# A change to a kernel

A Trainium2 kernel in raw Bass. Each change is traced through the code before it is run; then its result is given, and at the end why.

## The inputs

The reference program's inputs, by name, type and shape:

~~~text
L0_attn_x: float32 [2, 4096, 512]
L0_attn_time_maa_x: float32 [512]
L0_attn_time_maa: float32 [4, 1, 1, 512]
L0_attn_maa_w1: float32 [128, 512]
L0_attn_maa_w2: float32 [4, 32, 512]
L0_attn_decay_w1: float32 [64, 512]
L0_attn_decay_w2: float32 [64, 512]
L0_attn_aaa_w1: float32 [16, 512]
L0_attn_aaa_w2: float32 [16, 512]
L0_attn_kkk_w1: float32 [16, 512]
L0_attn_kkk_w2: float32 [16, 512]
L0_attn_gate_w1: float32 [128, 512]
L0_attn_gate_w2: float32 [128, 512]
L0_attn_ma_w1: float32 [16, 512]
L0_attn_ma_w2: float32 [16, 512]
L0_attn_mk_w1: float32 [16, 512]
L0_attn_mk_w2: float32 [16, 512]
L0_attn_time_decay: float32 [512]
L0_attn_time_faaaa: float32 [512]
L0_attn_time_aaaaa: float32 [512]
L0_attn_time_misc_a: float32 [512]
L0_attn_time_misc_k: float32 [512]
L0_attn_Wr: float32 [512, 512]
L0_attn_Wk: float32 [512, 512]
L0_attn_Wv: float32 [512, 512]
L0_attn_Wo: float32 [512, 512]
L0_attn_ln_w: float32 [512]
L0_attn_ln_b: float32 [512]
L0_ffn_weight_q: int8 [512, 512]
L0_ffn_weight_scale: float32 [512]
L0_ffn_bias: float32 [512]
~~~

## The kernel

This version passes the check below. Parts that the changes do not touch are left out, as marked.

~~~python
from contextlib import ExitStack
import concourse.bass as bass
from concourse import mybir
F32 = mybir.dt.float32
BF16 = mybir.dt.bfloat16
I32 = mybir.dt.int32
ALU = mybir.AluOpType
ACT = mybir.ActivationFunctionType
AX = mybir.AxisListType
P = 128
HS = 32
CHUNK = 32
HALF = CHUNK // 2
TB = 64
# ... lines 15 to 17 left out
KK_FLOOR = 1e-24
SIG_FLOOR = 2.0 ** -60
SS_SCALE = 2.0 ** 20
# ... lines 21 to 24 left out
def count(i, per_tile, k):
    return i * per_tile + k
def rwkv_ffn_kernel(nc, a, out):
    B, T, C = a["x"].shape
    KB = C // P
    QH = P // HS
    NC = TB // CHUNK
    G = KB * B * NC
    GS = KB * B
    TOK = B * TB
    W = KB * TOK
    NT = T // TB
    assert TOK == P and W == 512 and C % P == 0
    with ExitStack() as ctx:
        def sb(name, shape, dt=F32):
            return ctx.enter_context(nc.sbuf_tensor(name, shape, dt))
        def sem(name):
            return ctx.enter_context(nc.semaphore(name))
# ... lines 43 to 53 left out
        maa_x, faaaa, ln_w, ln_b = (sb(n, [P, KB]) for n in ("maa_x", "faaaa", "ln_w", "ln_b"))
        maa = sb("maa", [P, 4, KB])
        ffn_scale, ffn_bias = sb("ffn_scale", [P, C]), sb("ffn_bias", [P, C])
# ... lines 57 to 66 stand in the diff
        mask_cross_T = sb("mask_cross_T", [P, CHUNK])
        mask_half = sb("mask_half", [P, CHUNK])
        ident_half = sb("ident_half", [P, HALF])
        chunk_reset = sb("chunk_reset", [P, W], BF16)
        one_row = sb("one_row", [P, 1])
        minus_half = sb("minus_half", [P, 1])
        gn_eps = sb("gn_eps", [P, 1])
        ss_shift = sb("ss_shift", [P, 1])
        xin = sb("xin", [P, C])
        bn1, mv1, rs1 = sb("bn1", [P, 6]), sb("mv1", [P, 2]), sb("rs1", [P, 2])
        xn = sb("xn", [P, C])
        xT = sb("xT", [P, KB, B, TB + 1])
        xx = sb("xx", [P, KB, B, TB])
        mix = sb("mix", [P, KB, B, TB])
        lo = sb("lo", [P, TOK])
        XWA, XK, XV, XRG = range(4)
        xm = [sb(f"xm_{n}", [P, KB, B, TB]) for n in ("wa", "k", "v", "rg")]
        hid = [sb(f"hid_{n}", [P, TOK]) for n in ("wa", "k", "g")]
# ... lines 85 to 87 left out
        cum = sb("cum", [P, W])
        ga, gma, gmk = sb("ga", [P, W]), sb("gma", [P, W]), sb("gmk", [P, W])
        kraw, kk, sq, rn = (sb(n, [P, W]) for n in ("kraw", "kk", "sq", "rn"))
# ... lines 91 to 96 stand in the diff
        spare = w_ffn_int[:].rearrange("p k n two -> p (k n two)").bitcast(F32)
        spare_used = [0]
        def in_spare(groups):
            lo_, hi_ = spare_used[0], spare_used[0] + groups * HS
            assert hi_ <= KB * C * 2
            spare_used[0] = hi_
            return spare[:, lo_:hi_].rearrange("p (g t) -> p g t", t=HS)
# ... lines 104 to 111 stand in the diff
        et = in_spare(G)
        pt = in_spare(G)
        pw = sb("pw", [P, G, 2, HALF])
        px = pm[:, :, 0, :]
        tx = sb("tx", [P, G, CHUNK])
        rhs_sb = sb("rhs_sb", [P, GS, HS])
        u_sb = sb("u_sb", [P, GS, HS])
        state = [sb(f"state{n}", [P, GS, HS]) for n in range(2)]
        s_old = in_spare(GS)
        s_new = in_spare(GS)
        r_raw = in_spare(G)
        gate = sb("gate", [P, W])
# ... lines 124 to 129 stand in the diff
        qs = sb("qs", [P, 3])
        q_bf = sb("q_bf", [P, C], BF16)
        qT = sb("qT", [P, KB, TOK], BF16)
        x2b = sb("x2b", [P, C])
        o_sb = sb("o_sb", [P, C])
# ... lines 135 to 167 stand in the diff
        plain_loads = [
            (t[:], a[n].rearrange("(k p) n -> p k n", p=P)) for t, n in (
# ... lines 170 to 204 left out
        GH, SH = G // 2, GS // 2
# ... lines 206 to 227 left out
        STEPS = 2 * NC
        @block.sync
        def _(sp):
# ... lines 231 to 263 left out
            sp.wait_ge(stored, 32 * NT)
        @block.gpsimd
        def _(pool):
            steps = [0]
            def then(ins):
                steps[0] += 1
                ins.then_inc(pool_const, 1)
                pool.wait_ge(pool_const, steps[0])
            pool.memset(w_maa2[:], 0.0).then_inc(zeroed, 1)
            pool.memset(w_hwa[:], 0.0).then_inc(zeroed, 1)
# ... lines 274 to 280 stand in the diff
            then(pool.memset(minus_half[:], -0.5))
            then(pool.memset(gn_eps[:], GN_EPS))
            then(pool.memset(ss_shift[:], 0.5 * LN_SS_SCALE))
            then(pool.memset(one_row[ONE_ROW:ONE_ROW + 1, :], 1.0))
            then(pool.memset(chunk_reset[:].rearrange("p (g t) -> p g t", t=CHUNK)[:, :, 0:1], 0.0))
            def keep(t, base, per_row, per_col, compare=ALU.is_ge, fill=0.0):
                then(pool.affine_select(out=t, in_=t, compare_op=compare, fill=fill, base=base,
                                        pattern=[[per_col, t.shape[1]]], channel_multiplier=per_row))
            keep(ident[:], 0, 1, -1, ALU.not_equal, 1.0)
# ... lines 290 to 296 stand in the diff
                keep(mask_b[q, 0, :], -1, -1, 1)
                keep(mask_b[q, 0, HALF:], -HALF, 1, 0)
# ... lines 299 to 307 left out
            def mul(out_, in0, in1):
                return nc.gpsimd.tensor_tensor(out_, in0, in1, ALU.mult)
            def add(out_, in0, in1):
# ... lines 311 to 330 left out
            def score_parts(m, h):
# ... lines 332 to 337 left out
                add(pw[:, g, 1, :], pw[:, g, 0, :],
                    ident_half[:].unsqueeze(1).to_broadcast([P, GH, HALF])).then_inc(g_t0, 1)
            def cross_part(m, h):
                g = half(h)
                mul(et[:, g], mt[:, g], mask_cross_T[:].unsqueeze(1).to_broadcast([P, GH, CHUNK])).then_inc(g_et, 1)
            def enter(m):
                pool.wait_ge(v_pl, count(m, 1, 1))
                pl = plast[:].unsqueeze(2).to_broadcast([P, G, CHUNK])
                pool.wait_ge(v_k, count(m, 1, 1))
                mul(kl, kt[:], pl).then_inc(g_kl, 1)
                mul(bl, bt[:], pl).then_inc(g_bl, 1)
# ... lines 349 to 354 stand in the diff
                pl = plast[:].rearrange("p (g c) -> p g c", c=NC)[:, s, c:c + 1].to_broadcast([P, SH, HS])
                mul(s_old[:, s], state[c % 2][:, s], pl).then_inc(g_sold, 1)
            def add_bonus(n):
                pool.wait_ge(v_z2, count(n, 1, 1))
                add(yc[:], yc[:], rkv[:]).then_inc(g_z3, 1)
            def norm2_rstd(n):
                pool.wait_ge(v_st2, count(n, 3, 3))
                nc.gpsimd.tensor_tensor(rs2[:, 1:2], rs2[:, 0:1], minus_half[:], ALU.pow).then_inc(g_rs2, 1)
            def residual_bias(n):
                add(x2b[:], xres[:], ffn_bias[:]).then_inc(g_x2b, 1)
# ... lines 365 to 368 left out
            def tile_step(i, mix=True, project=True, solve=True, finish=True):
# ... lines 370 to 375 left out
                if solve:
# ... lines 377 to 379 left out
                    for h in range(2):
                        decayed_state(m, 0, h)
# ... lines 382 to 389 stand in the diff
                    mixed_inputs(j, XWA, XK)
                if finish:
# ... lines 392 to 414 left out
        def _(act):
            def run(out_, in_, func, **kw):
                return nc.scalar.activation(out_, in_, func, **kw)
# ... lines 418 to 425 left out
            def low_rank(i):
                act.wait_ge(p_lo, count(i, 1, 1))
                run(lo[:], fb[1][:, 0:TOK], ACT.Tanh).then_inc(a_lo, 1)
# ... lines 429 to 433 left out
            def gate_hidden(i):
                act.wait_ge(p_hg, count(i, 1, 1))
                run(hid[2][:], fb[1][:, 0:TOK], ACT.Tanh).then_inc(a_hg, 1)
            def keys(i):
                act.wait_ge(p_k, count(i, 1, 1))
                act.wait_ge(g_k4, count(i, 1, 0))
                run(kraw[:], fb[0][:], ACT.Copy).then_inc(a_k, 1)
            def decay_gate(i):
                act.wait_ge(p_z, count(i, 1, 1))
                run(z[:], fb[2][:], ACT.Copy).then_inc(a_z, 1)
# ... lines 444 to 449 stand in the diff
                act.wait_ge(v_b, count(i, 1, 0))
                run(ga[:], fb[0][:], ACT.Sigmoid).then_inc(a_a, 1)
            def ma_gate(i):
                act.wait_ge(p_ma, count(i, 1, 1))
                run(gma[:], fb[1][:], ACT.Sigmoid).then_inc(a_ma, 1)
            def mk_gate(i):
                act.wait_ge(p_mk, count(i, 1, 1))
                run(gmk[:], fb[0][:], ACT.Sigmoid).then_inc(a_mk, 1)
            def log_sigmoid(i):
                act.wait_ge(v_sigc, count(i, 1, 1))
# ... lines 460 to 469 stand in the diff
                act.wait_ge(v_pl, count(i, 1, 0))
                run(pdec[:, :, 1:], cum_c, ACT.Exp, scale=DECAY_SCALE).then_inc(a_p, 1)
            def key_decay(i):
                act.wait_ge(v_wm, count(i, 1, 1))
                run(z[:], z[:], ACT.Exp).then_inc(a_ew, 1)
            def queries(i):
                act.wait_ge(p_r, count(i, 1, 1))
                act.wait_ge(v_q, count(i, 1, 0))
# ... lines 478 to 484 stand in the diff
                run(pw[:, half(h), 0, :], stacked_pairs(rb[h])[:, :, 0, :], ACT.Copy).then_inc(done, 1)
            def power1(m, h):
                act.wait_ge(p_p1, count(m, 2, h + 1))
                act.wait_ge(g_t0, count(m, 2, h + 1))
                run(pw[:, half(h), 0, :], stacked(rb[h]), ACT.Copy).then_inc(a_p1, 1)
            def cross(m, h):
                act.wait_ge(p_et, count(m, 2, h + 1))
                run(mt[:, half(h), 0:HALF], stacked(rb[h], 1), ACT.Copy).then_inc(a_et, 1)
            def solution(m, c, h):
                act.wait_ge(p_u, count(m, STEPS, step(c, h)))
# ... lines 495 to 517 stand in the diff
                    ACT.Copy).then_inc(a_qT, 1)
# ... lines 519 to 536 stand in the diff
                if project:
                    log_sigmoid(i)
                if solve:
                    power(m, 0, p_p2, a_p2)
                    power(m, 1, p_p2, a_p2)
# ... lines 542 to 593 left out
        def _(dve):
            V = nc.vector
            def tt(out_, in0, in1, op):
                return V.tensor_tensor(out_, in0, in1, op)
            def by_chunk(t):
                return t[:].rearrange("p (g t) -> p g t", t=CHUNK)
# ... lines 600 to 612 left out
            def shift_mix(i):
# ... lines 614 to 616 left out
                for k in range(KB):
                    ins = V.scalar_tensor_tensor(mix[:, k], xx[:, k], maa_x[:, k:k + 1], xT[:, k, :, 1:],
                                                 ALU.mult, ALU.add)
                ins.then_inc(v_mix, 1)
            def mixed_inputs(i, first, last):
                for n in range(first, last + 1):
# ... lines 623 to 625 left out
                    for k in range(KB):
                        ins = V.scalar_tensor_tensor(
                            xm[n][:, k], bank[:, k * TOK:(k + 1) * TOK].rearrange("p (b t) -> p b t", b=B),
                            maa[:, g, k:k + 1], xx[:, k], ALU.add, ALU.mult)
                    ins.then_inc(v_xm, 1)
            def removal_keys(i):
                dve.wait_ge(p_kkk, count(i, 1, 1))
                dve.wait_ge(a_k, count(i, 1, 1))
                tt(kk[:], fb[1][:], kraw[:], ALU.add).then_inc(v_kk, 1)
            def decay_sums(i):
                dve.wait_ge(a_sig, count(i, 1, 1))
# ... lines 637 to 644 stand in the diff
                V.scalar_tensor_tensor(kmod[:], gma[:], -1.0, ga[:], ALU.add, ALU.mult).then_inc(v_k1, 1)
            def key_decay(i):
                dve.wait_ge(a_lnsig, count(i, 1, 1))
                tt(z[:], z[:], lnsig[:], ALU.min).then_inc(v_w, 1)
                dve.wait_ge(v_w, count(i, 1, 1))
                dve.wait_ge(a_mk, count(i, 1, 1))
# ... lines 651 to 657 stand in the diff
                dve.wait_ge(a_pinv, count(i, 1, 1))
                V.scalar_tensor_tensor(bt[:], by_chunk(ga), -1.0, by_chunk(pinv), ALU.mult,
                                       ALU.mult).then_inc(v_b, 1)
                dve.wait_ge(g_k4, count(i, 1, 1))
                tt(kt[:], by_chunk(kmod), by_chunk(pinv), ALU.mult).then_inc(v_k, 1)
            def decayed(i):
                dve.wait_ge(v_kkn, count(i, 1, 1))
                dve.wait_ge(a_p, count(i, 1, 1))
                dve.wait_ge(p_rhs, count(i, STEPS, 0))
                tt(aq[:, :, 0, :], by_chunk(kk), pdec[:, :, 0:CHUNK], ALU.mult).then_inc(v_a, 1)
                dve.wait_ge(a_r, count(i, 1, 1))
                tt(aq[:, :, 1, :], r_raw, pdec[:, :, 1:], ALU.mult).then_inc(v_q, 1)
            def enter(m):
                dve.wait_ge(a_p, count(m, 1, 1))
# ... lines 672 to 679 stand in the diff
                dve.wait_ge(g_bl, count(m, 1, 1))
                V.transpose(pm[:, :, 2, :], bl).then_inc(v_blT, 1)
            def masked(out_, bank, mask):
                return tt(out_.rearrange("p g j t -> p g (j t)"),
                          bank[:].rearrange("p (g j) -> p g j", j=2 * CHUNK),
                          mask[:].rearrange("p j t -> p (j t)").unsqueeze(1).to_broadcast([P, GH, 2 * CHUNK]),
                          ALU.mult)
            def scores_b(m, h):
                dve.wait_ge(p_sb, count(m, 2, h + 1))
# ... lines 689 to 713 left out
            def inverse(m, h):
                dve.wait_ge(p_t, count(m, 2, h + 1))
                tt(tx[:, half(h), HALF:], stacked(rb[h]), tx[:, half(h), HALF:], ALU.add).then_inc(v_t, 1)
            def right_hand_sides(m, c, h):
                dve.wait_ge(p_rhs, count(m, STEPS, step(c, h)))
                V.transpose(rhs_sb[:, step_half(h)], step_part(step_bank(c, h), RHS)).then_inc(v_rhs, 1)
            def update_state(m, c, h):
                s = step_half(h)
                dve.wait_ge(p_s, count(m, STEPS, step(c, h)))
                V.transpose(s_new[:, s], step_part(step_bank(c, h), NEW)).then_inc(v_snew, 1)
# ... lines 724 to 736 stand in the diff
                    ins = V.tensor_scalar(yc[:, c], yc[:, c], ln_w[:, k:k + 1], ln_b[:, k:k + 1], ALU.mult,
                                          ALU.add)
                ins.then_inc(v_z2, 1)
            def gate_heads(n):
                dve.wait_ge(g_z3, count(n, 1, 1))
                dve.wait_ge(a_g, count(n, 1, 1))
                tt(yc[:], yc[:], gate[:], ALU.mult).then_inc(v_yg, 1)
            def residual(n):
                dve.wait_ge(p_o, count(n, 1, 1))
# ... lines 746 to 763 left out
            def quantised_rows(n):
                dve.wait_ge(v_qs, count(n, 3, 3))
                V.tensor_scalar(x2n[:], x2n[:], qs[:, 2:3], ROUND, ALU.mult, ALU.add).then_inc(v_q1, 1)
                dve.wait_ge(v_q1, count(n, 1, 1))
                V.tensor_scalar(q_bf[:], x2n[:], ROUND, 127.0, ALU.subtract, ALU.min).then_inc(v_q2, 1)
            def feed_forward(n):
                dve.wait_ge(p_ffn, count(n, 1, 1))
                V.scalar_tensor_tensor(o_sb[:], ob[:], qs[:, 1:2], ffn_scale[:], ALU.mult,
                                       ALU.mult).then_inc(v_ffn, 1)
            def tile_step(i, mix=True, project=True, solve=True, finish=True):
                j, m, n = i + 1, i - 1, i - 2
# ... lines 775 to 780 stand in the diff
                    norm_input(j)
                if solve:
                    scores_k(m, 0)
                if project:
                    removal_keys(i)
                if mix:
                    normalised(j)
                if solve:
                    scores_k(m, 1)
# ... lines 790 to 796 stand in the diff
                if solve:
# ... lines 798 to 806 stand in the diff
                    add_power(m, 0, v_t2)
                if solve:
                    transpose_power(m, 1, POWER3, a_p3, v_p3T)
                    add_power(m, 1, v_t2)
                if project:
# ... lines 812 to 817 stand in the diff
                    head_norm(n)
# ... lines 819 to 822 left out
                if finish:
# ... lines 824 to 857 left out
                if finish:
                    feed_forward(n)
# ... lines 860 to 870 stand in the diff
            with dve.Fori(2, NT - 1) as i:
# ... lines 872 to 876 left out
        def _(pe):
            mm = nc.tensor.matmul
# ... lines 879 to 900 left out
            def transposed_input(i):
                pe.wait_ge(v_xn, count(i, 1, 1))
                pe.wait_ge(a_mk, count(i, 1, 0))
                for k in range(KB):
                    ins = nc.tensor.transpose(fb[0][:, k * TOK:(k + 1) * TOK], xn[:, k * P:(k + 1) * P], ident[:])
                ins.then_inc(p_xT, 1)
            def low_rank(i):
                pe.wait_ge(v_mix, count(i, 1, 1))
                pe.wait_ge(a_r, count(i, 1, 0))
                full(fb[1], w_maa1, mix, [0]).then_inc(p_lo, 1)
            def mixed_input(i, n, blocks):
                if blocks[0] == 0:
                    if n == XWA:
                        pe.wait_ge(a_lo, count(i, 1, 1))
                        pe.wait_ge(a_v, count(i, 1, 0))
                    if n == XV:
                        pe.wait_ge(v_xm, count(i, 4, XWA + 1))
                    if n == XRG:
                        pe.wait_ge(v_xm, count(i, 4, XV + 1))
                ins = second(fb[MIX_BANK[n]], w_maa2[:, (1, 2, 3, 0)[n], :], lo, blocks)
                if blocks[-1] == KB - 1:
                    ins.then_inc(p_xm, 1)
# ... lines 923 to 935 left out
            def removal_keys(i, blocks):
                if blocks[0] == 0:
                    pe.wait_ge(a_hid, count(i, 2, 2))
                ins = second(fb[1], w2[:, KKK, :], hid[1], blocks)
                if blocks[-1] == KB - 1:
                    ins.then_inc(p_kkk, 1)
            def decay_gate(i, blocks):
                if blocks[0] == 0:
                    pe.wait_ge(v_xm, count(i, 4, XRG + 1))
                ins = second(fb[2], w2[:, DEC, :], hid[0], blocks)
                if blocks[-1] == KB - 1:
                    ins.then_inc(p_z, 1)
            def a_gate(i, blocks):
                if blocks[0] == 0:
                    pe.wait_ge(a_k, count(i, 1, 1))
                ins = second(fb[0], w2[:, AAA, :], hid[0], blocks)
                if blocks[-1] == KB - 1:
                    ins.then_inc(p_a, 1)
            def ma_gate(i, blocks):
                if blocks[0] == 0:
                    pe.wait_ge(v_kk, count(i, 1, 1))
# ... lines 957 to 966 stand in the diff
                ins = second(fb[0], w2[:, MK, :], hid[1], blocks)
                if blocks[-1] == KB - 1:
                    ins.then_inc(p_mk, 1)
            def queries(i, blocks):
                if blocks[0] == 0:
                    pe.wait_ge(g_xm, count(i, 4, XRG + 1))
                    pe.wait_ge(a_ma, count(i, 1, 1))
                ins = full(fb[1], w_r, xm[XRG], blocks)
# ... lines 975 to 998 stand in the diff
                ins = second(fb[0], w_gate2, hid[2], blocks)
                if blocks[-1] == KB - 1:
                    ins.then_inc(p_g, 1)
            def scores(bank, h, part, keys_):
                for n, g, q in part_of(half_systems(h), part):
                    ins = mm(bank[q, 64 * n:64 * n + 64], keys_[q, g, :],
# ... lines 1005 to 1021 left out
            def power1(m, h, part):
                if part == 0:
                    pe.wait_ge(g_pt, count(m, 2, h + 1))
                    pe.wait_ge(g_ps, count(m, 2, h + 1))
                    hold()
                for n, g, q in part_of(half_systems(h), part):
                    ins = mm(rb[h][q, HALF * n:HALF * (n + 1)], pt[q, g, :], pw[q, g, 0, :], start=True, stop=True)
                if part == 1:
                    ins.then_inc(p_p1, 1)
# ... lines 1031 to 1056 left out
            def cross(m, h, part):
                if part == 0:
                    pe.wait_ge(g_et, count(m, 2, h + 1))
                    pe.wait_ge(v_t3, count(m, 2, h + 1))
                    hold()
                product(h, part, 1, et, lambda q, g: pw[q, g, 1, :], p_et)
# ... lines 1063 to 1068 left out
            def from_values(m, c, h, part):
                bank = step_bank(c, h)
                if part == 0:
                    if h == 0:
                        pe.wait_ge(v_klT, count(m, 1, 1))
                    pe.wait_ge(v_km, count(m, 2, h + 1))
                    if c == 1:
                        pe.wait_ge(v_t, count(m, 2, h + 1))
                    hold()
                for j, g, q in part_of(step_systems(c, h), part):
                    mm(bank[q, 3 * CHUNK * j:3 * CHUNK * (j + 1)], vT[q, g, :], km[q, g].rearrange("p j t -> p (j t)"),
                       start=(j == 0), stop=False, skip_group_check=True)
# ... lines 1081 to 1088 left out
            def solve_step(m, c, h):
# ... lines 1090 to 1096 left out
                ins.then_inc(p_u, 1)
            def from_solutions(m, c, h):
                bank = step_bank(c, h)
                if c == 0 and h == 0:
                    pe.wait_ge(v_blT, count(m, 1, 1))
                pe.wait_ge(a_u, count(m, STEPS, step(c, h)))
                hold()
                for j, g, q in step_systems(c, h):
                    ins = mm(bank[q, 3 * CHUNK * j + CHUNK:3 * CHUNK * (j + 1)], u_sb[q, SH * h + j, :],
# ... lines 1106 to 1121 stand in the diff
                    ins.then_inc(p_o, 1)
            def quantised(n):
                pe.wait_ge(v_q2, count(n, 1, 1))
                for k in range(KB):
                    ins = nc.tensor.transpose(ob[:].bitcast(BF16)[:, k * TOK:(k + 1) * TOK],
                                              q_bf[:, k * P:(k + 1) * P], ident_bf[:])
                ins.then_inc(p_qT, 1)
            def feed_forward(n):
                pe.wait_ge(a_qT, count(n, 1, 1))
                for k in range(KB):
                    ins = mm(ob[:], qT[:, k, :], w_ffn[:, k, :], start=(k == 0), stop=(k == KB - 1))
                ins.then_inc(p_ffn, 1)
            def tile_step(i, mix=True, project=True, solve=True, finish=True):
# ... lines 1135 to 1138 left out
                    keys(i, [2])
                    keys(i, [3])
# ... lines 1141 to 1253 stand in the diff
                    from_state(m, 0, 1)
                    from_values(m, 1, 0, 0)
                if finish:
                    project_out(n, [3])
# ... lines 1258 to 1339 left out
~~~

## The check

Each version is built for the chip and then run in the instruction-level simulator with its race detector on. The run must end, and the outputs must be finite and agree with the reference within bounds. A version can fail by a data race, a semaphore race, a deadlock, NaN or inf, wrong values, a read of memory that it has not written, or a refusal by the build. The simulator fills memory that was never written with NaN and refuses most reads of bytes that still belong to an earlier tile.

## Change 1, to the kernel above

~~~diff
--- before.py
+++ after.py
@@ -57,10 +57,7 @@
         ident = sb("ident", [P, P])
         ident_bf = sb("ident_bf", [P, P], BF16)
         ident32 = sb("ident32", [P, HS])
-        head_ones = sb("head_ones", [P, P])
-        head_avg = sb("head_avg", [P, P])
-        head_center = sb("head_center", [P, P])
-        head_f = sb("head_f", [P, KB, P])
+        faaaa_T = sb("faaaa_T", [P, KB, HS])
         mask_b = sb("mask_b", [P, 2, CHUNK])
         mask_k = sb("mask_k", [P, 2, CHUNK])
         mask_half_T = sb("mask_half_T", [P, CHUNK])
@@ -91,6 +88,7 @@
         kmod = sb("kmod", [P, W])
         pdec = sb("pdec", [P, G, CHUNK + 1])
         pinv = sb("pinv", [P, W])
+        kss = sb("kss", [P, G])
         val = sb("val", [P, W])
         aq = sb("aq", [P, G, 2, CHUNK])
         bt, kt = sb("bt", [P, G, CHUNK]), sb("kt", [P, G, CHUNK])
@@ -104,8 +102,11 @@
         plast = sb("plast", [P, G])
         vT = sb("vT", [P, G, HS])
         bl, kl = in_spare(G), in_spare(G)
-        val_kept = in_spare(G)
+        vT_raw = in_spare(G)
+        v_sum = sb("v_sum", [P, G])
         qk = in_spare(G)
+        qkT = sb("qkT", [P, G, HS])
+        rk = sb("rk", [P, G])
         pm = sb("pm", [P, G, 3, CHUNK])
         km = sb("km", [P, G, 3, CHUNK])
         mt = sb("mt", [P, G, CHUNK])
@@ -124,6 +125,7 @@
         rkv = sb("rkv", [P, W])
         xres = sb("xres", [P, C])
         y_sb, yc, ysq = sb("y_sb", [P, W]), sb("yc", [P, W]), sb("ysq", [P, W])
+        gn_var = sb("gn_var", [P, G])
         gn_rstd = sb("gn_rstd", [P, W])
         bn2, mv2, rs2 = sb("bn2", [P, 6]), sb("mv2", [P, 2]), sb("rs2", [P, 2])
         x2n = sb("x2n", [P, C])
@@ -135,33 +137,33 @@
         banks = [ctx.enter_context(nc.psum_tensor(f"bank{n}", [P, 512], F32)) for n in range(8)]
         fb, ob, rb = banks[:3], banks[3], banks[4:]
         MIX_BANK = (2, 0, 2, 2)
-        (loaded, x_loaded, res_loaded, stored, zeroed, pool_const, dve_const, const_done) = (
+        (loaded, x_loaded, res_loaded, stored, zeroed, pool_const, const_done) = (
             sem(n) for n in ("loaded", "x_loaded", "res_loaded", "stored", "zeroed", "pool_const",
-                             "dve_const", "const_done"))
+                             "const_done"))
         pe_turns = sem("pe_turns")
-        (p_xT, p_lo, p_xm, p_hid, p_hg, p_z, p_a, p_ma, p_mk, p_k, p_kkk, p_ss, p_v, p_r) = (
-            sem(f"p_{n}") for n in "xT lo xm hid hg z a ma mk k kkk ss v r".split())
-        (v_st1, v_xn, v_xx, v_mix, v_xm, v_sigc, v_w, v_cum, v_kk, v_ss, v_kkn, v_a, v_b, v_k1,
+        (p_xT, p_lo, p_xm, p_hid, p_hg, p_z, p_a, p_ma, p_mk, p_k, p_kkk, p_v, p_r) = (
+            sem(f"p_{n}") for n in "xT lo xm hid hg z a ma mk k kkk v r".split())
+        (v_st1, v_xn, v_xx, v_mix, v_xm, v_sigc, v_w, v_cum, v_kk, v_sqT, v_kss, v_ss, v_rn, v_kkn, v_a, v_b, v_k1,
          v_wm, v_k, v_q) = (
             sem(f"v_{n}") for n in
-            "st1 xn xx mix xm sigc w cum kk ss kkn a b k1 wm k q".split())
+            "st1 xn xx mix xm sigc w cum kk sqT kss ss rn kkn a b k1 wm k q".split())
         (a_carry, a_xT, a_lo, a_hid, a_hg, a_z, a_sig, a_a, a_ma, a_mk, a_k, a_sq, a_lnsig, a_p, a_pinv,
          a_lnss, a_rn, a_ew, a_v, a_r) = (
             sem(f"a_{n}") for n in
             "carry xT lo hid hg z sig a ma mk k sq lnsig p pinv lnss rn ew v r".split())
         g_rs1, g_xm, g_k2, g_k3, g_k4, g_b0 = (sem(f"g_{n}") for n in "rs1 xm k2 k3 k4 b0".split())
-        (p_sb, p_sk, p_p1, p_p2, p_p3, p_t3, p_et, p_t, p_rhs, p_u, p_s, p_g, p_rk) = (
-            sem(f"p_{n}") for n in "sb sk p1 p2 p3 t3 et t rhs u s g rk".split())
-        (v_pl, v_vT, v_kept, v_blT, v_klT, v_pm, v_mt, v_km, v_px, v_p1T, v_t1, v_p2T, v_t2, v_p3T, v_t3, v_t3T, v_t,
+        (p_sb, p_sk, p_p1, p_p2, p_p3, p_t3, p_et, p_t, p_rhs, p_u, p_s, p_g) = (
+            sem(f"p_{n}") for n in "sb sk p1 p2 p3 t3 et t rhs u s g".split())
+        (v_pl, v_vraw, v_vsum, v_vT, v_qkT, v_rk, v_blT, v_klT, v_pm, v_mt, v_km, v_px, v_p1T, v_t1, v_p2T, v_t2, v_p3T, v_t3, v_t3T, v_t,
          v_rhs, v_snew, v_state, v_rkv) = (
             sem(f"v_{n}") for n in
-            "pl vT kept blT klT pm mt km px p1T t1 p2T t2 p3T t3 t3T t rhs snew state rkv".split())
+            "pl vraw vsum vT qkT rk blT klT pm mt km px p1T t1 p2T t2 p3T t3 t3T t rhs snew state rkv".split())
         a_p1, a_p2, a_p3, a_et, a_u, a_y, a_g = (sem(f"a_{n}") for n in "p1 p2 p3 et u y g".split())
-        g_bl, g_kl, g_qk, g_pt, g_ps, g_et, g_t0, g_sold = (sem(f"g_{n}") for n in "bl kl qk pt ps et t0 sold".split())
-        p_yc, p_var, p_o, p_qT, p_ffn = (sem(f"p_{n}") for n in "yc var o qT ffn".split())
-        (v_z1, v_z2, v_yg, v_x2, v_st2, v_x2n, v_qs, v_q1, v_q2, v_ffn) = (
-            sem(f"v_{n}") for n in "z1 z2 yg x2 st2 x2n qs q1 q2 ffn".split())
-        a_yc, a_ysq, a_lnv, a_rstd, a_qT = (sem(f"a_{n}") for n in "yc ysq lnv rstd qT".split())
+        g_bl, g_kl, g_qk, g_qkf, g_rkv, g_pt, g_ps, g_et, g_t0, g_sold = (sem(f"g_{n}") for n in "bl kl qk qkf rkv pt ps et t0 sold".split())
+        p_o, p_qT, p_ffn = (sem(f"p_{n}") for n in "o qT ffn".split())
+        (v_ysqT, v_yvar, v_yrs, v_z1, v_z2, v_yg, v_x2, v_st2, v_x2n, v_qs, v_q1, v_q2, v_ffn) = (
+            sem(f"v_{n}") for n in "ysqT yvar yrs z1 z2 yg x2 st2 x2n qs q1 q2 ffn".split())
+        a_ysq, a_lnv, a_rstd, a_qT = (sem(f"a_{n}") for n in "ysq lnv rstd qT".split())
         g_z3, g_rs2, g_x2b, g_out = (sem(f"g_{n}") for n in "z3 rs2 x2b out".split())
         x_tiles = a["x"].rearrange("b (n t) c -> n b t c", t=TB)
         out_tiles = out.rearrange("b (n t) c -> n b t c", t=TB)
@@ -274,7 +276,7 @@
             pool.memset(w_hk[:], 0.0).then_inc(zeroed, 1)
             pool.memset(w2[:], 0.0).then_inc(zeroed, 1)
             pool.memset(state[0][:], 0.0).then_inc(v_state, 2)
-            for t in (ident, ident_bf, ident32, head_ones, one_row, xT):
+            for t in (ident, ident_bf, ident32, one_row, xT):
                 then(pool.memset(t[:], 0.0))
             for t in (mask_b, mask_k, mask_half_T, mask_cross_T, mask_half, chunk_reset, pdec):
                 then(pool.memset(t[:], 1.0))
@@ -290,7 +292,6 @@
             keep(ident_bf[:], 0, 1, -1, ALU.not_equal, 1.0)
             for h in range(QH):
                 q = quad(h)
-                then(pool.memset(head_ones[q, q], 1.0))
                 keep(ident32[q, :], 0, 1, -1, ALU.not_equal, 1.0)
                 keep(mask_k[q, 0, :], -1, -1, 1)
                 keep(mask_k[q, 1, :], 0, -1, 1)
@@ -349,6 +350,13 @@
             def bonus(m):
                 pool.wait_ge(v_q, count(m, 1, 1))
                 mul(qk, aq[:, :, 1, :], kt[:]).then_inc(g_qk, 1)
+            def weighted_bonus(m):
+                pool.wait_ge(v_qkT, count(m, 1, 1))
+                by_block = qkT[:].rearrange("p (k n) t -> p k n t", k=KB)
+                mul(by_block, by_block, faaaa_T[:].unsqueeze(2).to_broadcast([P, KB, B * NC, HS])).then_inc(g_qkf, 1)
+            def bonus_values(m):
+                pool.wait_ge(v_rk, count(m, 1, 1))
+                mul(qkT[:], vT_raw, rk[:].unsqueeze(2).to_broadcast([P, G, HS])).then_inc(g_rkv, 1)
             def decayed_state(m, c, h):
                 pool.wait_ge(v_state, count(m, STEPS, step(c, h)))
                 s = step_half(h)
@@ -382,8 +390,12 @@
                     bonus(m)
                 if project:
                     key_gate(i)
+                if solve:
+                    weighted_bonus(m)
                 if finish:
                     add_bonus(n)
+                if solve:
+                    bonus_values(m)
                 if project:
                     removal_and_decay(i)
                 if mix:
@@ -444,6 +456,7 @@
                 run(sig[:], fb[2][:], ACT.Sigmoid).then_inc(a_sig, 1)
             def squares(i):
                 act.wait_ge(v_kk, count(i, 1, 1))
+                act.wait_ge(v_sqT, count(i, 1, 0))
                 run(sq[:], kk[:], ACT.Square).then_inc(a_sq, 1)
             def a_gate(i):
                 act.wait_ge(p_a, count(i, 1, 1))
@@ -460,10 +473,10 @@
                 run(lnsig[:], lnsig[:], ACT.Ln).then_inc(a_lnsig, 1)
             def log_squares(i):
                 act.wait_ge(v_ss, count(i, 1, 1))
-                run(rn[:], rn[:], ACT.Ln, scale=SS_SCALE).then_inc(a_lnss, 1)
+                run(kss[:], kss[:], ACT.Ln, scale=SS_SCALE).then_inc(a_lnss, 1)
             def exponentials(i):
                 act.wait_ge(a_lnss, count(i, 1, 1))
-                run(rn[:], rn[:], ACT.Exp, scale=-0.5, bias=ss_shift[:]).then_inc(a_rn, 1)
+                run(kss[:], kss[:], ACT.Exp, scale=-0.5, bias=ss_shift[:]).then_inc(a_rn, 1)
                 act.wait_ge(v_cum, count(i, 1, 1))
                 run(pinv[:], cum[:], ACT.Exp, scale=-DECAY_SCALE).then_inc(a_pinv, 1)
                 cum_c = cum[:].rearrange("p (g t) -> p g t", t=CHUNK)
@@ -478,7 +491,7 @@
                 run(r_raw, fb[1][:].rearrange("p (g t) -> p g t", t=CHUNK), ACT.Copy).then_inc(a_r, 1)
             def values(i):
                 act.wait_ge(p_v, count(i, 1, 1))
-                act.wait_ge(v_kept, count(i, 1, 0))
+                act.wait_ge(v_vraw, count(i, 1, 0))
                 run(val[:], fb[2][:], ACT.Copy).then_inc(a_v, 1)
             def power(m, h, ready, done):
                 act.wait_ge(ready, count(m, 2, h + 1))
@@ -495,23 +508,23 @@
                 run(u_sb[:, step_half(h)], solutions(step_bank(c, h)), ACT.Copy).then_inc(a_u, 1)
             def outputs(m, c, h):
                 act.wait_ge(v_snew, count(m, STEPS, step(c, h)))
-                act.wait_ge(p_yc, count(m, 1, 0))
+                act.wait_ge(v_z1, count(m, 1, 0))
                 run(y_sb[:].rearrange("p (g c t) -> p g c t", c=NC, t=CHUNK)[:, step_half(h), c, :],
                     step_part(step_bank(c, h), OUT), ACT.Copy).then_inc(a_y, 1)
             def output_gate(m):
                 act.wait_ge(p_g, count(m, 1, 1))
                 act.wait_ge(v_yg, count(m, 1, 0))
                 run(gate[:], fb[0][:], ACT.Copy).then_inc(a_g, 1)
-            def centred(n):
-                act.wait_ge(p_yc, count(n, 1, 1))
-                run(ysq[:], ob[:], ACT.Square).then_inc(a_ysq, 1)
-                run(yc[:], ob[:], ACT.Copy).then_inc(a_yc, 1)
+            def squared_heads(n):
+                act.wait_ge(a_y, count(n, STEPS, STEPS))
+                act.wait_ge(v_ysqT, count(n, 1, 0))
+                run(ysq[:], y_sb[:], ACT.Square).then_inc(a_ysq, 1)
             def log_variance(n):
-                act.wait_ge(p_var, count(n, 1, 1))
-                run(gn_rstd[:], ob[:], ACT.Ln, bias=gn_eps[:]).then_inc(a_lnv, 1)
+                act.wait_ge(v_yvar, count(n, 1, 1))
+                run(gn_var[:], gn_var[:], ACT.Ln, scale=1.0 / HS, bias=gn_eps[:]).then_inc(a_lnv, 1)
             def inverse_deviation(n):
                 act.wait_ge(a_lnv, count(n, 1, 1))
-                run(gn_rstd[:], gn_rstd[:], ACT.Exp, scale=-0.5).then_inc(a_rstd, 1)
+                run(gn_var[:], gn_var[:], ACT.Exp, scale=-0.5).then_inc(a_rstd, 1)
             def quantised(n):
                 act.wait_ge(p_qT, count(n, 1, 1))
                 run(qT[:], ob[:].bitcast(BF16)[:, 0:W].rearrange("p (k t) -> p k t", k=KB),
@@ -519,18 +532,17 @@
             def tile_step(i, mix=True, project=True, solve=True, finish=True):
                 j, m, n = i + 1, i - 1, i - 2
                 if finish:
-                    centred(n)
+                    squared_heads(n)
                 if project:
                     keys(i)
                     squares(i)
                     decay_gate(i)
                     a_gate(i)
-                if solve:
-                    power1(m, 0)
                 if project:
                     ma_gate(i)
                     mk_gate(i)
                 if solve:
+                    power1(m, 0)
                     power1(m, 1)
                 if finish:
                     log_variance(n)
@@ -637,8 +649,12 @@
                 V.tensor_scalar(lnsig[:], sig[:], SIG_FLOOR, None, ALU.max).then_inc(v_sigc, 1)
                 V.tensor_tensor_scan(cum[:], chunk_reset[:], sig[:], 0.0, ALU.mult, ALU.add).then_inc(v_cum, 1)
             def key_norm(i):
-                dve.wait_ge(p_ss, count(i, 1, 1))
-                V.tensor_scalar(rn[:], fb[2][:], KK_FLOOR, None, ALU.max).then_inc(v_ss, 1)
+                dve.wait_ge(a_sq, count(i, 1, 1))
+                V.transpose(by_chunk(rn), by_chunk(sq)).then_inc(v_sqT, 1)
+                dve.wait_ge(v_sqT, count(i, 1, 1))
+                V.tensor_reduce(kss[:], by_chunk(rn), AX.X, ALU.add).then_inc(v_kss, 1)
+                dve.wait_ge(v_kss, count(i, 1, 1))
+                V.tensor_scalar(kss[:], kss[:], KK_FLOOR, None, ALU.max).then_inc(v_ss, 1)
             def key_gate(i):
                 dve.wait_ge(a_ma, count(i, 1, 1))
                 dve.wait_ge(g_k4, count(i, 1, 0))
@@ -651,7 +667,8 @@
                 V.scalar_tensor_tensor(z[:], z[:], -0.5, gmk[:], ALU.add, ALU.mult).then_inc(v_wm, 1)
             def removal_directions(i):
                 dve.wait_ge(a_rn, count(i, 1, 1))
-                dve.wait_ge(v_kk, count(i, 1, 1))
+                V.transpose(by_chunk(rn), kss[:].unsqueeze(2).to_broadcast([P, G, CHUNK])).then_inc(v_rn, 1)
+                dve.wait_ge(v_rn, count(i, 1, 1))
                 tt(kk[:], kk[:], rn[:], ALU.mult).then_inc(v_kkn, 1)
             def undecayed(i):
                 dve.wait_ge(g_b0, count(i, 1, 1))
@@ -672,8 +689,12 @@
                 V.tensor_copy(plast[:].unsqueeze(2), pdec[:, :, CHUNK:]).then_inc(v_pl, 1)
             def token_major_values(m):
                 dve.wait_ge(a_v, count(m, 1, 1))
-                V.transpose(vT[:], by_chunk(val)).then_inc(v_vT, 1)
-                V.tensor_copy(val_kept, by_chunk(val)).then_inc(v_kept, 1)
+                V.transpose(vT_raw, by_chunk(val)).then_inc(v_vraw, 1)
+                dve.wait_ge(v_vraw, count(m, 1, 1))
+                V.tensor_reduce(v_sum[:], vT_raw, AX.X, ALU.add).then_inc(v_vsum, 1)
+                dve.wait_ge(v_vsum, count(m, 1, 1))
+                V.scalar_tensor_tensor(vT[:], v_sum[:].unsqueeze(2).to_broadcast([P, G, HS]), -1.0 / HS, vT_raw,
+                                       ALU.mult, ALU.add).then_inc(v_vT, 1)
             def token_major_keys(m):
                 dve.wait_ge(g_kl, count(m, 1, 1))
                 V.transpose(km[:, :, 2, :], kl).then_inc(v_klT, 1)
@@ -724,13 +745,26 @@
                 dve.wait_ge(v_snew, count(m, STEPS, step(c, h)))
                 dve.wait_ge(g_sold, count(m, STEPS, step(c, h)))
                 tt(state[(c + 1) % 2][:, s], s_new[:, s], s_old[:, s], ALU.add).then_inc(v_state, 1)
+            def bonus_sums(m):
+                dve.wait_ge(g_qkf, count(m, 1, 1))
+                V.tensor_reduce(rk[:], qkT[:], AX.X, ALU.add).then_inc(v_rk, 1)
+            def bonus_rows(m):
+                dve.wait_ge(g_qk, count(m, 1, 1))
+                V.transpose(qkT[:], qk).then_inc(v_qkT, 1)
             def bonus(m):
-                dve.wait_ge(p_rk, count(m, 1, 1))
+                dve.wait_ge(g_rkv, count(m, 1, 1))
                 dve.wait_ge(g_z3, count(m, 1, 0))
-                tt(by_chunk(rkv), by_chunk(fb[1]), val_kept, ALU.mult).then_inc(v_rkv, 1)
+                V.transpose(by_chunk(rkv), qkT[:]).then_inc(v_rkv, 1)
+            def head_variance(n):
+                dve.wait_ge(a_ysq, count(n, 1, 1))
+                V.transpose(by_chunk(gn_rstd), by_chunk(ysq)).then_inc(v_ysqT, 1)
+                dve.wait_ge(v_ysqT, count(n, 1, 1))
+                V.tensor_reduce(gn_var[:], by_chunk(gn_rstd), AX.X, ALU.add).then_inc(v_yvar, 1)
             def head_norm(n):
                 dve.wait_ge(a_rstd, count(n, 1, 1))
-                tt(yc[:], yc[:], gn_rstd[:], ALU.mult).then_inc(v_z1, 1)
+                V.transpose(by_chunk(gn_rstd), gn_var[:].unsqueeze(2).to_broadcast([P, G, CHUNK])).then_inc(v_yrs, 1)
+                dve.wait_ge(v_yrs, count(n, 1, 1))
+                tt(yc[:], y_sb[:], gn_rstd[:], ALU.mult).then_inc(v_z1, 1)
                 dve.wait_ge(v_z1, count(n, 1, 1))
                 for k in range(KB):
                     c = slice(k * TOK, (k + 1) * TOK)
@@ -775,6 +809,9 @@
                 if solve:
                     enter(m)
                     scores_b(m, 0)
+                if finish:
+                    head_variance(n)
+                if solve:
                     token_major_values(m)
                     scores_b(m, 1)
                 if mix:
@@ -790,7 +827,11 @@
                 if project:
                     decay_sums(i)
                 if solve:
+                    bonus_rows(m)
                     transpose_power(m, 0, POWER1, a_p1, v_p1T)
+                if project:
+                    key_norm(i)
+                if solve:
                     transpose_power(m, 1, POWER1, a_p1, v_p1T)
                 if project:
                     key_gate(i)
@@ -798,9 +839,6 @@
                     token_major_keys(m)
                     transpose_power(m, 0, POWER2, a_p2, v_p2T)
                     add_power(m, 0, v_t1)
-                if project:
-                    key_norm(i)
-                if solve:
                     transpose_power(m, 1, POWER2, a_p2, v_p2T)
                     add_power(m, 1, v_t1)
                     transpose_power(m, 0, POWER3, a_p3, v_p3T)
@@ -812,6 +850,8 @@
                     key_decay(i)
                 if mix:
                     shift_mix(j)
+                if solve:
+                    bonus_sums(m)
                 if solve:
                     half_inverse(m, 0)
                 if finish:
@@ -860,11 +900,7 @@
             dve.wait_ge(loaded, ALL_LOADED)
             dve.wait_ge(const_done, 1)
             V.tensor_copy(w_ffn[:], w_ffn_int[:, :, :, 0])
-            for k in range(KB):
-                V.tensor_scalar(head_f[:, k, :], head_ones[:], faaaa[:, k:k + 1], None, ALU.mult)
-            V.tensor_scalar(head_avg[:], head_ones[:], 1.0 / HS, None, ALU.mult).then_inc(dve_const, 1)
-            dve.wait_ge(dve_const, 1)
-            tt(head_center[:], ident[:], head_avg[:], ALU.subtract).then_inc(const_done, 1)
+            V.transpose(faaaa_T[:], faaaa[:].unsqueeze(2).to_broadcast([P, KB, HS])).then_inc(const_done, 1)
             tile_step(-1, project=False, solve=False, finish=False)
             tile_step(0, solve=False, finish=False)
             tile_step(1, finish=False)
@@ -957,10 +993,6 @@
                 ins = second(fb[1], w2[:, MA, :], hid[0], blocks)
                 if blocks[-1] == KB - 1:
                     ins.then_inc(p_ma, 1)
-            def key_norm(i):
-                pe.wait_ge(a_sq, count(i, 1, 1))
-                pe.wait_ge(a_sig, count(i, 1, 1))
-                mm(fb[2][:], head_ones[:], sq[:], start=True, stop=True).then_inc(p_ss, 1)
             def mk_gate(i, blocks):
                 if blocks[0] == 0:
                     pe.wait_ge(a_a, count(i, 1, 1))
@@ -975,24 +1007,15 @@
                 if blocks[-1] == KB - 1:
                     ins.then_inc(p_r, 1)
             def gate_hidden(i):
-                pe.wait_ge(v_rkv, count(i, 1, 0))
+                pe.wait_ge(a_r, count(i, 1, 1))
                 full(fb[1], w_gate1, xm[XRG], [0]).then_inc(p_hg, 1)
             def values(i, blocks):
                 if blocks[0] == 0:
                     pe.wait_ge(g_xm, count(i, 4, XV + 1))
-                    pe.wait_ge(v_ss, count(i, 1, 1))
+                    pe.wait_ge(a_sig, count(i, 1, 1))
                 ins = full(fb[2], w_v, xm[XV], blocks)
                 if blocks[-1] == KB - 1:
                     ins.then_inc(p_v, 1)
-            def bonus(m, blocks):
-                if blocks[0] == 0:
-                    pe.wait_ge(g_qk, count(m, 1, 1))
-                for k in blocks:
-                    ins = mm(fb[1][:, k * TOK:(k + 1) * TOK], head_f[:, k, :],
-                             qk[:, k * B * NC:(k + 1) * B * NC].rearrange("p g t -> p (g t)"),
-                             start=True, stop=True)
-                if blocks[-1] == KB - 1:
-                    ins.then_inc(p_rk, 1)
             def output_gate(m, blocks):
                 if blocks[0] == 0:
                     pe.wait_ge(a_hg, count(m, 1, 1))
@@ -1106,16 +1129,10 @@
                              pm[q, g, 1:3].rearrange("p j t -> p (j t)"), start=False, stop=True,
                              skip_group_check=True)
                 ins.then_inc(p_s, 1)
-            def centre_heads(n):
-                pe.wait_ge(a_y, count(n, STEPS, STEPS))
-                pe.wait_ge(v_ffn, count(n, 1, 0))
-                mm(ob[:], head_center[:], y_sb[:], start=True, stop=True).then_inc(p_yc, 1)
-            def head_variance(n):
-                pe.wait_ge(a_yc, count(n, 1, 1))
-                mm(ob[:], head_avg[:], ysq[:], start=True, stop=True).then_inc(p_var, 1)
             def project_out(n, blocks):
                 if blocks[0] == 0:
                     pe.wait_ge(v_yg, count(n, 1, 1))
+                    pe.wait_ge(v_ffn, count(n, 1, 0))
                 for k in blocks:
                     ins = mm(ob[:], yc[:, k * TOK:(k + 1) * TOK], w_o[:, k, :], start=(k == 0), stop=(k == KB - 1))
                 if blocks[-1] == KB - 1:
@@ -1141,113 +1158,90 @@
                 if solve:
                     scores_b(m, 0, 0)
                     scores_b(m, 0, 1)
-                if finish:
-                    centre_heads(n)
                 if project:
                     removal_keys(i, [0, 1])
+                    removal_keys(i, [2, 3])
+                    decay_gate(i, [0, 1])
                 if solve:
                     scores_b(m, 1, 0)
                     scores_b(m, 1, 1)
                 if project:
-                    removal_keys(i, [2, 3])
-                    decay_gate(i, [0, 1])
                     decay_gate(i, [2, 3])
+                    a_gate(i, [0, 1])
+                    a_gate(i, [2, 3])
                 if solve:
                     scores_k(m, 0, 0)
                     scores_k(m, 0, 1)
                 if project:
-                    a_gate(i, [0, 1])
-                    a_gate(i, [2, 3])
-                if finish:
-                    head_variance(n)
+                    ma_gate(i, [0, 1])
+                    ma_gate(i, [2, 3])
+                    mk_gate(i, [0, 1])
                 if solve:
                     scores_k(m, 1, 0)
                     scores_k(m, 1, 1)
                     power1(m, 0, 0)
                 if project:
-                    ma_gate(i, [0, 1])
-                    ma_gate(i, [2, 3])
-                    mk_gate(i, [0, 1])
+                    mk_gate(i, [2, 3])
+                    queries(i, [0])
                 if solve:
                     power1(m, 0, 1)
                     power1(m, 1, 0)
                     power1(m, 1, 1)
-                if project:
-                    mk_gate(i, [2, 3])
-                    key_norm(i)
+                if mix:
+                    transposed_input(j)
+                if project:
+                    queries(i, [1])
+                    queries(i, [2])
                 if solve:
                     power2(m, 0, 0)
                     power2(m, 0, 1)
-                if project:
-                    queries(i, [0])
-                if solve:
                     power2(m, 1, 0)
-                if mix:
-                    transposed_input(j)
-                if project:
-                    queries(i, [1])
-                if solve:
                     power2(m, 1, 1)
+                if project:
+                    queries(i, [3])
+                    values(i, [0])
+                if solve:
                     power3(m, 0, 0)
-                if project:
-                    queries(i, [2])
-                if solve:
                     power3(m, 0, 1)
-                if project:
-                    queries(i, [3])
-                if solve:
                     power3(m, 1, 0)
                     power3(m, 1, 1)
                 if project:
-                    values(i, [0])
+                    values(i, [1])
+                    values(i, [2])
                 if solve:
                     half_inverse(m, 0, 0)
-                if project:
-                    values(i, [1])
-                if solve:
                     half_inverse(m, 0, 1)
                     half_inverse(m, 1, 0)
-                if project:
-                    values(i, [2])
-                if solve:
                     half_inverse(m, 1, 1)
                 if project:
                     values(i, [3])
+                if mix:
+                    low_rank(j)
                 if solve:
                     cross(m, 0, 0)
                     cross(m, 0, 1)
-                if mix:
-                    low_rank(j)
-                if solve:
                     cross(m, 1, 0)
+                    cross(m, 1, 1)
                 if mix:
                     mixed_input(j, XWA, [0, 1])
-                if solve:
-                    cross(m, 1, 1)
-                    from_values(m, 0, 0, 0)
-                if mix:
                     mixed_input(j, XWA, [2, 3])
                     mixed_input(j, XK, [0, 1])
                 if solve:
+                    from_values(m, 0, 0, 0)
                     from_values(m, 0, 0, 1)
-                if mix:
-                    mixed_input(j, XK, [2, 3])
-                if solve:
                     inverse(m, 0, 0)
                     inverse(m, 0, 1)
+                if mix:
+                    mixed_input(j, XK, [2, 3])
                 if finish:
                     project_out(n, [0])
                 if solve:
                     from_values(m, 0, 1, 0)
-                if finish:
-                    project_out(n, [1])
-                if solve:
                     from_values(m, 0, 1, 1)
                     inverse(m, 1, 0)
-                    bonus(m, [0, 1])
                     inverse(m, 1, 1)
-                    bonus(m, [2, 3])
-                if finish:
+                if finish:
+                    project_out(n, [1])
                     project_out(n, [2])
                 if solve:
                     from_state(m, 0, 0)
~~~

### Trace

1. Hunks, in order.
 - Buffers: `head_ones`, `head_avg`, `head_center`, `head_f` go; `faaaa_T`, `kss`, `v_sum`, `qkT`, `rk`, `gn_var` come; `val_kept` becomes `vT_raw` in the spare area.
 - Semaphores: `dve_const`, `p_ss`, `p_rk`, `p_yc`, `p_var`, `v_kept`, `a_yc` go; twelve come.
 - Pool: the `head_ones` memsets go; `weighted_bonus` and `bonus_values` come.
 - ScalarE: a wait in `squares`; `kss` in place; `values` waits `v_vraw`; `outputs` waits `v_z1`; `squared_heads`, `gn_var`; `power1(m, 0)` later.
 - VectorE: `key_norm`, `removal_directions`, `token_major_values`, `bonus_rows`, `bonus_sums`, `bonus`, `head_variance`, `head_norm`; setup shortened.
 - TensorE: `key_norm`, `bonus`, `centre_heads`, `head_variance` go; waits change in `gate_hidden`, `values`, `project_out`; projection blocks are regrouped.

2. Sizes. W = 512 and TOK = 128 give KB = 4, B = 2, G = 16, GS = 8, C = 512. Removed per partition: 3 × 512 + 2048 = 3584 bytes. Added: 512 + 2048 + 4 × 64 = 2816 bytes. SBUF shrinks, and `vT_raw` takes the 16 groups of `val_kept`. Each changed name tuple matches its string; the first `v_` list, for example, has 20 of each.

3. Key norm, values. Does a block transpose put the right head together? The Trainium skill's VectorE page says a DVE transpose works on 32×32 blocks. Block g in quadrant q of `sq` is [channel, t], so `rn` becomes [t, g, channel] and `kss[t, g]` is one head's sum. Broadcasting `kss` over 32 columns and transposing gives `rn[channel, g, t] = kss[t, g]`, which is what `head_ones` produced. It closes.

4. Key norm, ordering. `a_sq` is awaited before the transpose, `v_sqT` before the reduce, `v_kss` before the floor. ScalarE takes `v_ss` and then `a_lnss`; VectorE takes `a_rn`, transposes, and waits `v_rn`. Does dropping `dve.wait_ge(v_kk, ...)` expose `kk`? `squares` waits `v_kk` and increments `a_sq`, which `key_norm` awaits, so both the write of `kk` and ScalarE's read of it are past. `sq` is guarded by `act.wait_ge(v_sqT, count(i, 1, 0))`: 0 on tile 0, 1 on tile 1.

5. Centred values. `vT` is now v minus its mean over the head. State, solutions and outputs are linear in v along the value dimension, and `state[0]` starts at zero, so `y_sb` arrives with zero head mean. That replaces `head_center`. The bonus still needs raw v, and `bonus_values` reads `vT_raw`. The scale `1.0 / HS` in `log_variance` supplies the division that `head_avg` did.

6. Bonus values. `qkT` is [t, g, channel]; `faaaa_T[p, k, j]` is `faaaa` of channel j in that quadrant, and g = (k n) matches `by_block`. The sum gives `rk[t, g]`, multiplied into `vT_raw` and transposed into `rkv`. This is the former quantity.

7. Bonus buffers. `qkT` passes VectorE (`v_qkT`), Pool (`g_qkf`), VectorE's reduce (`v_rk`), Pool (`g_rkv`), VectorE. Every transfer is awaited. The next `bonus_rows` follows `bonus` on VectorE. `vT_raw` and `rk` are rewritten only after VectorE passed `g_rkv` for the previous tile. `qk` is rewritten by Pool after the next `v_q`, which follows `bonus_rows` in VectorE's queue.

8. The removed reader of `v_rkv`. Does `add_bonus` still see a finished `rkv`? It waits only `v_z2`. The producing transpose is issued in the previous step, before that `v_z2`; the VectorE queue is strict FIFO, and the next operation starts after the pipe drains. The kernel relies on the same property where four loop instructions carry one increment. The write back is guarded by `g_z3`.

9. Head norm. `squared_heads` waits all `a_y` of tile n; for n = 0 that is 4. `outputs` overwrites `y_sb` only after `v_z1` reaches m, so tile n = m − 1 has been read. `gn_rstd` is used twice: the reduce ends at `v_yvar`, which precedes `a_rstd`, and only then does the second transpose overwrite it. `yc` is now written by VectorE; its former TensorE reader is past because `residual` waited `p_o` of the previous tile.

10. `const_done`. Pool's increment brings it to 1 and the single transpose to 2, the same total as before. `faaaa_T` is written after `loaded`, and Pool reads it behind a `v_qkT` of the same engine that comes later.

11. PSUM banks. `fb[2]`: `values` waits `a_sig`, issued after the `z` copy on ScalarE, so both readers of the decay gate are done. `ob`: `project_out` takes over `v_ffn` from `centre_heads`, and nothing else uses `ob` between its four blocks.

12. `fb[1]`: `gate_hidden` waits `a_r` in place of `v_rkv`. Could it overwrite `low_rank(j)` before ScalarE has read it? Its call is left out. In the old code it needed `v_rkv` of tile i − 1; if it runs in step i for tile i, TensorE's `bonus(m)` of that step had to precede it, and that stands after `mixed_input(j, XWA, ...)`, which waits `a_lo`. So `a_lo` is behind it. With no mixing, `a_r` itself covers the last reader.

13. Deadlock, first half. TensorE runs `scores_k(m, 0)` after `a_gate`, which waits only `a_k`. VectorE then reaches `removal_keys`, giving `v_kk`; ScalarE passes `squares` and `a_gate`; `ma_gate` and `mk_gate` follow. ScalarE's `power1(m, 0)` now stands after `mk_gate`, and TensorE issues `mk_gate(i, [2, 3])` before `power1(m, 0, 1)`. No cycle.

14. Deadlock, second half. VectorE's `bonus_rows` needs `g_qk`, which Pool issues before `key_gate`. `bonus_sums` needs `g_qkf`, issued after Pool's `key_gate`, itself fed by VectorE's earlier `key_gate`. `bonus_values` stands after `add_bonus`, which needs `head_norm`; VectorE's `bonus` already needed `g_z3` of that tile, so it stands after `head_norm`. `low_rank(j)` moves ahead of `cross`, but `shift_mix` precedes VectorE's `half_inverse`, whose TensorE inputs come before `low_rank`. The solve products keep their relative order.

15. Operands. All new tensors are fp32 in SBUF at partition 0; Pool touches no PSUM. The transposes of step-0 broadcasts are the unusual form, and the Trainium skill does not say that one is refused; this stays a residual doubt. The argument order `AX.X, ALU.add` cannot be compared with a printed call either.

16. Weighing. No fault follows from the printed lines. The riskiest access is Pool's read of `rkv` without a wait on `v_rkv`; `pool.wait_ge(v_z2, count(n, 1, 1))` closes it through VectorE's order. What remains is the omitted call of `gate_hidden` and the broadcast transposes. The forecast is a pass.

Verdict before the run: it passes the check (chance of passing: 77 in 100).

### Result

The version passed the check.

## Why change 1 passed

A near version deadlocked:

~~~text
DeadlockException: Deadlock detected!
simulate(): machine quiescent with 48 timeline(s) still parked — deadlock:
  core 0 I-1219: parked on SemWait { wait: SyncWait { sync_type: semaphore, id: 203, ant_name: Some("a_p1"), wait_mode: sem_ge_imm, wait_value: Some(1), wait_reg: None }, receive_overhead_ns: 7 }
  core 0 I-2381: parked on SemWait { wait: SyncWait { sync_type: semaphore, id: 149, ant_name: Some("a_ma"), wait_mode: sem_ge_imm, wait_value: Some(2), wait_reg: None }, receive_overhead_ns: 29 }
[cut]
~~~

From that version to this one:

~~~diff
--- before.py
+++ after.py
@@ -539,10 +539,9 @@
                     decay_gate(i)
                     a_gate(i)
-                if solve:
-                    power1(m, 0)
                 if project:
                     ma_gate(i)
                     mk_gate(i)
                 if solve:
+                    power1(m, 0)
                     power1(m, 1)
                 if finish:
~~~

The easiest place to break is the regrouped TensorE order against ScalarE's queue. TensorE now issues `queries(i, [0])` before `power1(m, 0, 1)`. `queries` waits `pe.wait_ge(a_ma, count(i, 1, 1))`, and only part 1 of TensorE's `power1` increments `p_p1`. ScalarE's `power1(m, 0)` waits that `p_p1`, so it must stand after `ma_gate(i)`, which raises `a_ma`. This version puts it after `ma_gate(i)` and `mk_gate(i)`.

The near version put `power1(m, 0)` before them. ScalarE then waited `p_p1`, TensorE waited `a_ma` in `queries`, and each stood behind the other. The message agrees: I-2381 is parked on `a_ma` at 2, which is `count(1, 1, 1)`, likely TensorE's `queries` in `tile_step(1)`. I-1219 is parked on `a_p1` at 1, likely VectorE's `transpose_power(m, 0, ...)` with m = 0. The ScalarE wait on `p_p1` is not in the printed part of the message; the code prints it in ScalarE's `power1`.

The deciding rule comes from the code: each engine meets its waits in its own program order, so two queues must not cross. The rest holds by the waits printed with the new transposes and reduces, such as `v_sqT` and `v_kss`.

The trace in hindsight. The forecast was right. Step 13 decided it, and names ScalarE's moved `power1(m, 0)`, but omits the wait on `a_ma` in `queries(i, [0])`, the edge that closes the cycle in the near version; its "No cycle" holds.

Step 8 is false in "the next operation starts after the pipe drains": the Trainium skill's VectorE page says an operation that is not held starts earlier, and that the drain is not a data-visibility fence. The simulator pass leaves the chip side open.

Steps 8, 10, 12 and 14 rest partly on left-out lines: the call of VectorE's `bonus`, Pool's `const_done` increment and the call of `gate_hidden`. The pass settles for the checker the broadcast transposes and the order `AX.X, ALU.add` doubted in step 15.

To carry over. When matmul blocks are regrouped on TensorE, list for each block moved ahead of a product the semaphore it waits on, and check that the engine raising it does not first wait for that product.
